# A change to a kernel

A Trainium2 kernel in raw Bass. Each change is traced through the code before it is run; then its result is given, and at the end why.

## The inputs

The reference program's inputs, by name, type and shape:

~~~text
x: float32 [16, 112, 112, 96]
L0_conv_qkv_w: float32 [96, 288]
L0_conv_qkv_b: float32 [288]
L0_conv_proj_w: float32 [96, 96]
L0_conv_proj_b: float32 [96]
L0_conv_rel_bias: float32 [169, 3]
L0_conv_ln1_g: float32 [96]
L0_conv_ln1_b: float32 [96]
L0_conv_ln2_g: float32 [96]
L0_conv_ln2_b: float32 [96]
L0_conv_fc1_w: float32 [96, 384]
L0_conv_fc1_b: float32 [384]
L0_conv_fc2_w: float32 [384, 96]
L0_conv_fc2_b: float32 [96]
L1_conv_dw_kernel: float32 [3, 3, 1, 96]
L1_conv_dw_bias: float32 [96]
L1_conv_pw_kernel: float32 [1, 1, 96, 96]
L1_conv_pw_bias: float32 [96]
L1_conv_gamma: float32 [96]
L1_conv_beta: float32 [96]
L1_conv_moving_mean: float32 [96]
L1_conv_moving_var: float32 [96]
~~~

## The kernel

This version passes the check below. Parts that the changes do not touch are left out, as marked.

~~~python
from contextlib import ExitStack
import numpy as np
import concourse.bass as bass
from concourse import mybir
ALU = mybir.AluOpType
ACT = mybir.ActivationFunctionType
F32 = mybir.dt.float32
AX_X = mybir.AxisListType.X
WS, SHIFT = 7, 3
NT = WS * WS
HW, C, HEADS = 112, 96, 3
HD = C // HEADS
NWIN = HW // WS
TOK = WS * HW
PT_ = WS * NWIN
HALF = TOK // 2
HID = 4 * C
MC = HID // 128
PAIRS = NWIN // 2
PAIR = 64 + NT
SLOTS = HEADS * PAIRS
QUADS = PAIRS // 2
HALVES = ((0, 4), (4, 3))
SCALE = float(HD) ** -0.5
PACKED = ((("q", 1), ("q", 2), ("q", 0), ("k", 0)), (("q", 0), ("k", 0), ("q", 1), ("q", 2)))
HEAD_OF = ((1, 0), (2, 2), (0, 1))
ROWS_OF = ((0, 0), (1, 3), (2, 2))
APART = 2
LN_EPS, BN_EPS = 1e-4, 1e-3
MASKED = -100.0
MAP_W = HW + 2
AREA = 10
AREAS = 6
TOP_ROWS, LOW_ROWS = 5, 2
ACT_NORM = HALVES[0][1]
BIAS_LOADS = NT + 1
UNROLL = 4
def swin_conv_kernel(nc, x, qkv_w, qkv_b, proj_w, proj_b, rel_bias_rt, ln1_g, ln1_b, ln2_g, ln2_b,
                     fc1_w, fc1_b, fc2_w, fc2_b, dw_kernel, dw_bias, pw_kernel, pw_bias, gamma, beta,
                     moving_mean, moving_var, eye, rolled_eye, mask, head_blocks, out):
    B = x.shape[0]
    NS = B * NWIN
    x_chunks = x.rearrange("b h (c j) f -> (b h c) (j f)", j=WS)
    out_rows = out.rearrange("b h w f -> (b h) w f")
    def nth(strip, tiles, tile):
        if strip > NS - 1:
            return tiles * NS
        return tiles * strip + tile + 1
    def wait(eng, sem, count):
        if count <= 0:
            return
        eng.wait_ge(sem, count)
    def has(strip):
        return 0 <= strip < NS
    def steps(eng, step, first=-2):
        for t in range(first, NS + 4):
            step(t, t % UNROLL)
    def area_of_strip(s):
        image, k = divmod(s, NWIN)
        if k == 0:
            return (4 + image % 2) * AREA
        return (3 if k == NWIN - 1 else k % 3) * AREA
    def area_below_strip(s):
        image, k = divmod(s, NWIN)
        return area_of_strip(image * NWIN + (k + 1) % NWIN)
    with ExitStack() as ctx:
        def sb(name, *shape):
            return ctx.enter_context(nc.sbuf_tensor(name, list(shape), F32))
        def sem(name):
            return ctx.enter_context(nc.semaphore(name))
        ident = sb("ident", 128, 128)
        roll = sb("roll", PT_, PT_)
# ... lines 73 to 77 left out
        w1 = sb("w1", C, HID)
        w2 = sb("w2", 128, MC, C)
        wpw = sb("wpw", C + 1, C)
# ... lines 81 to 86 left out
        table_load = sb("table_load", 1, 2)
        x_in = sb("x_in", PT_, 4, WS, C)
        xn = sb("xn", PT_, WS, C)
        x1 = sb("x1", PT_, WS, C)
        x1n = sb("x1n", PT_, WS, C)
# ... lines 92 to 98 left out
        probT = sb("probT", PAIR, HEADS, QUADS, PAIR)
        attnT = sb("attnT", C + 1, NT, NWIN)
        x1T = sb("x1T", C, TOK)
        hT = sb("hT", 128, MC, TOK)
        acc = sb("acc", C + 1, 2, WS, HW)
# ... lines 104 to 111 left out
        bank = [ctx.enter_context(nc.psum_tensor(f"bank{i}", [128, 512], F32)) for i in range(8)]
# ... lines 113 to 116 left out
        x_loaded = [sem(f"x_loaded{i}") for i in range(4)]
        out_stored = [sem(f"out_stored{i}") for i in range(2)]
        xt_psum, q_psum, k_psum, v_psum = sem("xt_psum"), sem("q_psum"), sem("k_psum"), sem("v_psum")
        s_psum, pt_psum, o_psum, proj_psum = sem("s_psum"), sem("pt_psum"), sem("o_psum"), sem("proj_psum")
        x1t_psum, h_psum, y_psum = sem("x1t_psum"), sem("h_psum"), sem("y_psum")
        pw_psum = sem("pw_psum")
        xt_ready, q_ready, k_copied, exp_done = sem("xt_ready"), sem("q_ready"), sem("k_copied"), sem("exp_done")
        k0_moved, half_scored = sem("k0_moved"), sem("half_scored")
        pt_ready, o_ready, x1t_ready = sem("pt_ready"), sem("o_ready"), sem("x1t_ready")
        h_ready, ymap_ready, out_ready = sem("h_ready"), sem("ymap_ready"), sem("out_ready")
        xn_ready, x1n_ready = sem("xn_ready"), sem("x1n_ready")
        s_biased, max_ready, sum_done, rec_ready = sem("s_biased"), sem("max_ready"), sem("sum_done"), sem("rec_ready")
        v_ready, x1_ready = sem("v_ready"), sem("x1_ready")
# ... lines 130 to 137 left out
        xn_rest, x1n_rest = sem("xn_rest"), sem("x1n_rest")
# ... lines 139 to 144 left out
        rows = x1[0:1].rearrange("p j f -> p (j f)")
# ... lines 146 to 153 left out
        def _(sp):
# ... lines 155 to 170 left out
            for dst, src in ((proj_b_row, proj_b), (pw_b_row, pw_bias), (beta_row, beta),
                             (mean_row, moving_mean)):
                sp.dma_start(dst, src.rearrange("(u f) -> u f", u=1)).then_inc(rows_loaded, 16)
            def load(t, phase):
                s = t + 3
                if not has(s):
                    return
                slot = (phase + 3) % UNROLL
                wait(sp, x1_ready, nth(t - 1, 2, 1))
                image, k = s // NWIN, s % NWIN
                first = (image * HW + k * WS + SHIFT) * NWIN
                wrapped = (image * HW + (k + 1) % NWIN * WS) * NWIN
                top = (WS - SHIFT) * NWIN
                dst = x_in[:, slot].rearrange("p j f -> p (j f)")
                sp.dma_start(dst[0:top], x_chunks[first:first + top]).then_inc(x_loaded[slot], 16)
                sp.dma_start(dst[top:PT_], x_chunks[wrapped:wrapped + PT_ - top]).then_inc(x_loaded[slot], 16)
# ... lines 187 to 198 left out
            def move_keys(t):
                if not has(t + 1):
                    return
                for u, (a, b) in enumerate(((96, 64), (32, 0))):
                    wait(sp, q_ready, nth(t + 1, 2, u))
                    sp.dma_start(k0[b:b + HD, :], qk[a:a + HD, u * HALF:(u + 1) * HALF]).then_inc(k0_moved, 16)
            def step(t, phase):
                load(t, phase)
                move_keys(t)
                store(t, phase)
            load(-3, 1)
            load(-2, 2)
            sp.wait_ge(dve_set, 6)
            sp.dma_start(wproj[C:C + 1], proj_row).then_inc(row_moved, 16)
            sp.wait_ge(dve_set, 11)
            sp.dma_start(wpw[C:C + 1], pw_row).then_inc(row_moved, 16)
            sp.wait_ge(pool_cleared, 1)
# ... lines 216 to 229 left out
        def _(pe):
# ... lines 231 to 252 left out
            def scores(t):
                if not has(t):
                    return
                wait(pe, q_ready, nth(t, 2, 1))
                wait(pe, k_copied, nth(t, 1, 0))
                wait(pe, k0_moved, 32 * (t + 1))
                wait(pe, pt_ready, nth(t - 1, 3, 0))
                wait(pe, ymap_ready, nth(t - 2, 2, 0))
                wait(pe, out_ready, nth(t - 5, 2, 1))
# ... lines 262 to 289 left out
            def queries_keys(t):
                if not has(t + 1):
                    return
                wait(pe, xt_ready, nth(t + 1, 2, 1))
                for u in range(2):
                    pe.matmul(bank[3 + u][:, 0:HALF], wqk[:, u, :], xT[:, u * HALF:(u + 1) * HALF],
                              start=True, stop=True).then_inc(q_psum, 1)
                wait(pe, x1_ready, nth(t - 1, 2, 0))
                for u in range(2):
                    mm = pe.matmul(bank[5][64 * u:64 * u + 64, 0:HALF], wk12[:], xT[:, u * HALF:(u + 1) * HALF],
                                   start=True, stop=True)
                mm.then_inc(k_psum, 1)
            def values(t, i):
                if not has(t + 1):
                    return
                if i == 0:
                    wait(pe, ymap_ready, nth(t - 2, 2, 1))
                else:
                    wait(pe, q_ready, nth(t + 1, 2, 0))
                for q in range(2 * i, 2 * i + 2):
                    for side in range(2):
                        for odd in range(2):
                            w = 4 * q + 2 * odd + side
                            at = (2 * (q % 2) + side) * C
                            mm = pe.matmul(bank[(7, 3)[i]][64 * odd:64 * odd + NT, at:at + C],
                                           xT[:, w * NT:(w + 1) * NT], wv[:], start=True, stop=True)
                mm.then_inc(v_psum, 1)
            def turn_x1(t):
                if not has(t - 1):
                    return
                wait(pe, x1n_rest, nth(t - 1, 1, 0))
                for i, (js, b) in enumerate(((range(4, 7), 0), (range(0, 4), 1))):
                    if i == 1:
                        wait(pe, x1n_ready, nth(t - 1, 1, 0))
                    wait(pe, s_biased, nth(t, 3, i))
                    if not has(t):
                        wait(pe, (pt_ready, ymap_ready)[i], (nth(t - 1, 3, 0), nth(t - 2, 2, 0))[i])
                    for a, j in enumerate(js):
                        mm = pe.transpose(bank[b][0:C, a * PT_:(a + 1) * PT_], x1n[:, j, :], ident[0:PT_, 0:PT_])
                    mm.then_inc(x1t_psum, 1)
            def hidden(t, half):
                if not has(t - 1):
                    return
                for i in range(MC * half, MC * (half + 1)):
                    m = i % MC
                    first, n = ((0, 4), (4, 3))[half]
                    if m == 0:
                        wait(pe, x1t_ready, nth(t - 1, 2, 1 - half))
                    if i == 0:
                        wait(pe, k_copied, nth(t + 1, 1, 0))
                    elif i == 1:
                        wait(pe, x1_ready, nth(t - 1, 2, 1))
                    elif i == 2:
                        wait(pe, x1t_ready, nth(t - 1, 2, 0))
                    else:
                        wait(pe, h_ready, nth(t - 1, 6, i - 3))
                    pe.matmul(bank[(5, 6, 0)[m]][:, 0:n * PT_], w1[:, m * 128:(m + 1) * 128],
                              x1T[:, first * PT_:(first + n) * PT_], start=True, stop=True).then_inc(h_psum, 1)
            def second_layer(t, half):
                if not has(t - 1):
                    return
                first, n = ((0, 4), (4, 3))[half]
                b = (1, 7)[half]
                if half == 0:
                    wait(pe, x1t_ready, nth(t - 1, 2, 1))
                    wait(pe, x1_ready, nth(t - 1, 2, 1))
                else:
                    wait(pe, v_ready, nth(t + 1, 2, 0))
                    wait(pe, ymap_ready, nth(t - 2, 2, 1))
                for a in range(n):
                    pe.matmul(bank[b][0:C, a * PT_:(a + 1) * PT_], x1[:, first + a, :], ident[0:PT_, 0:PT_],
                              is_transpose=True, start=(a == 0), stop=False)
                for m in range(MC):
                    wait(pe, h_ready, nth(t - 1, 6, 3 * half + m))
                    mm = pe.matmul(bank[b][0:C, 0:n * PT_], w2[:, m, :], hT[:, m, first * PT_:(first + n) * PT_],
                                   start=False, stop=(m == MC - 1))
                mm.then_inc(y_psum, 1)
            prob_flat = prob[0:PAIR].rearrange("p a m -> p (a m)")
            def turn_probs(t, h):
                wait(pe, p_ready, nth(t, 3, h))
                if h == 0:
                    wait(pe, h_ready, nth(t - 1, 6, 5))
                elif h == 1:
                    wait(pe, v_ready, nth(t + 1, 2, 1))
                else:
                    wait(pe, out_ready, nth(t - 4, 2, 0))
                    wait(pe, q_ready, nth(t + 1, 2, 1))
                for q in range(QUADS):
                    mm = pe.transpose(bank[(0, 3, 4)[h]][0:PAIR, q * PAIR:(q + 1) * PAIR],
                                      prob_flat[:, (h * PAIRS + 2 * q) * 64:][:, 0:PAIR],
                                      ident[0:PAIR, 0:PAIR])
                mm.then_inc(pt_psum, 1)
            def weigh_values(t, phase, g):
                if g == 0:
                    wait(pe, v_ready, nth(t, 2, 1))
                    wait(pe, h_ready, nth(t - 1, 6, 4))
                wait(pe, pt_ready, nth(t, 3, g))
                for q in range(QUADS):
                    for side in range(2):
                        for odd in range(2):
                            rows = slice(64 * odd, 64 * odd + NT)
                            at = (2 * q + side) * NT
                            h = HEAD_OF[g][q // 2]
                            mm = pe.matmul(bank[5 + odd][h * HD:(h + 1) * HD, at:at + NT],
                                           vw[rows, phase % 2, q, side, h * HD:(h + 1) * HD],
                                           probT[rows, g, q, 64 * side:64 * side + NT], start=True, stop=True)
                if g == HEADS - 1:
                    mm.then_inc(o_psum, 1)
            def turn_x(t):
                if not has(t + 2):
                    return
                wait(pe, xn_ready, nth(t + 2, 1, 0))
                wait(pe, xn_rest, nth(t + 2, 1, 0))
                for i, (js, perm, b) in enumerate(((range(3, 7), ident[0:PT_, 0:PT_], 3), (range(0, 3), roll[:], 4))):
                    wait(pe, pt_ready, nth(t, 3, i + 1))
                    wait(pe, q_ready, nth(t + 1, 2, i))
                    wait(pe, v_ready, nth(t + 1, 2, 1))
                    wait(pe, out_ready, nth(t - 4, 2, 0))
                    for a, j in enumerate(js):
                        mm = pe.transpose(bank[b][0:C, a * PT_:(a + 1) * PT_], xn[:, j, :], perm)
                    mm.then_inc(xt_psum, 1)
            def pointwise(t, phase, i):
                if not has(t - 4):
                    return
                first, n = HALVES[i]
                if not has(t):
                    wait(pe, out_ready, nth(t - 5, 2, i))
                if i == 0:
                    wait(pe, tap_done, nth(t - 4, 9, 8))
                    wait(pe, q_ready, nth(t + 1, 2, 1))
                else:
                    wait(pe, s_biased, nth(t, 3, 2))
                for a in range(n):
                    mm = pe.matmul(bank[(4, 2)[i]][0:HW, a * C:(a + 1) * C], acc[:, phase % 2, first + a, :], wpw[:],
                                   start=True, stop=True)
                mm.then_inc(pw_psum, 1)
            def project(t):
                if not has(t):
                    return
                wait(pe, o_ready, nth(t, 1, 0))
                for i, (first, n, b) in enumerate(((0, 4, 5), (4, 3, 6))):
                    for a in range(n):
                        j = first + a
                        col = j - SHIFT if j >= SHIFT else j - SHIFT + WS
                        mm = pe.matmul(bank[b][0:PT_, a * C:(a + 1) * C],
                                       attnT[:, col * WS:(col + 1) * WS, :], wproj[:],
                                       start=True, stop=True)
                    mm.then_inc(proj_psum, 1)
            def step(t, phase):
                scores(t)
                queries_keys(t)
                values(t, 0)
                values(t, 1)
                turn_x1(t)
                pointwise(t, phase, 0)
                hidden(t, 0)
                hidden(t, 1)
                second_layer(t, 0)
                second_layer(t, 1)
                if has(t):
                    for h in range(HEADS):
                        turn_probs(t, h)
                    for h in range(HEADS):
                        weigh_values(t, phase, h)
                turn_x(t)
                pointwise(t, phase, 1)
                project(t)
            steps(pe, step)
        @block.scalar
        def _(act):
# ... lines 460 to 462 left out
            def exps(t, g):
                if not has(t):
                    return
                wait(act, shifted, nth(t, 3, g))
                p = prob[:, g * PAIRS:(g + 1) * PAIRS, 0:NT]
                act.activation(p, p, ACT.Exp).then_inc(exp_done, 1)
# ... lines 469 to 476 left out
            def keys(t):
                if not has(t + 1):
                    return
                wait(act, s_psum, nth(t, 1, 0))
                wait(act, k_psum, nth(t + 1, 1, 0))
                act.activation(k12[:], bank[5][:, 0:HALF], ACT.Identity, bias=bqkv[:, 2:3]).then_inc(k_copied, 1)
            def outputs(t, phase, i):
                if not has(t - 4):
                    return
                slot = phase % 2
                first, n = HALVES[i]
                if i == 0:
                    wait(act, out_stored[slot], 32 * ((t - 4) // 2))
                wait(act, pw_psum, nth(t - 4, 2, i))
                act.copy(o_tile[:, slot, first:first + n],
                         bank[(4, 2)[i]][0:HW, 0:n * C].rearrange("p (r f) -> p r f", r=n)).then_inc(out_ready, 1)
            def normalise(which, s, dst, src, ready):
                b = ln[which]
                wait(act, scale_ready[which], nth(s, 1, 0))
                for j in range(ACT_NORM):
                    last = act.activation(dst[:, j], src[:, j], ACT.Identity, bias=b["offset"][:, j:j + 1],
                                          scale=b["rstd"][:, j:j + 1])
                last.then_inc(ready, 1)
            def x1_turned(t):
                if not has(t - 1):
                    return
                wait(act, h_psum, nth(t - 2, 6, 5))
                for i, (first, n, b) in enumerate(((4, 3, 0), (0, 4, 1))):
                    wait(act, x1t_psum, nth(t - 1, 2, i))
                    act.copy(x1T[:, first * PT_:(first + n) * PT_], bank[b][0:C, 0:n * PT_]).then_inc(x1t_ready, 1)
            def gelus(t):
                if not has(t - 1):
                    return
                wait(act, y_psum, nth(t - 2, 2, 1))
                for i in range(2 * MC):
                    half, m = i // MC, i % MC
                    first, n = ((0, 4), (4, 3))[half]
                    wait(act, h_psum, nth(t - 1, 6, i))
                    act.activation(hT[:, m, first * PT_:(first + n) * PT_], bank[(5, 6, 0)[m]][:, 0:n * PT_],
                                   ACT.Gelu_apprx_tanh, bias=bfc1[:, m:m + 1]).then_inc(h_ready, 1)
            def probs_turned(t, h):
                if not has(t):
                    return
                wait(act, o_psum, nth(t - 1, 1, 0))
                wait(act, pt_psum, nth(t, 3, h))
                act.copy(probT[:, h].rearrange("p q n -> p (q n)"), bank[(0, 3, 4)[h]][0:PAIR, 0:QUADS * PAIR])\
                    .then_inc(pt_ready, 1)
            def attention_out(t):
                if not has(t):
                    return
                wait(act, proj_psum, nth(t - 1, 2, 1))
                wait(act, o_psum, nth(t, 1, 0))
                far = (WS - SHIFT) * WS
                slots = attnT[0:C].rearrange("p n (q o s) -> p o q s n", q=QUADS, o=2)
                outs = [bank[5 + odd][0:C, 0:PAIRS * NT].rearrange("p (q s n) -> p q s n", q=QUADS, s=2)
                        for odd in range(2)]
                for odd in range(2):
                    act.copy(slots[:, odd, :, :, 0:far], outs[odd][:, :, :, 0:far])
                shifted_slots = attnT[0:C].rearrange("p n (q k) -> p q k n", q=QUADS)
                act.copy(shifted_slots[:, :, 1:3, far:], outs[0][:, :, :, far:])
                act.copy(shifted_slots[:, :, 3, far:], outs[1][:, :, 0, far:])
                act.copy(shifted_slots[:, 1:QUADS, 0, far:], outs[1][:, 0:QUADS - 1, 1, far:])
                act.copy(shifted_slots[:, 0, 0, far:], outs[1][:, QUADS - 1, 1, far:]).then_inc(o_ready, 1)
            def x_turned(t, i):
                if not has(t + 2):
                    return
                first, n, b = ((0, 4, 3), (4, 3, 4))[i]
                wait(act, v_psum, nth(t + 1, 2, 1))
                wait(act, xt_psum, nth(t + 2, 2, i))
                src = bank[b][0:C, 0:n * PT_].rearrange("p (n w) -> p n w", w=NWIN)
                dst = xT[:].rearrange("p (w n) -> p n w", w=NWIN)[:, first * WS:(first + n) * WS, :]
                act.copy(dst, src).then_inc(xt_ready, 1)
            def into_map(t, half):
                if not has(t - 1):
                    return
                s = t - 1
                first, n = ((0, 4), (4, 3))[half]
                if half == 0:
                    wait(act, tap_done, nth(t - 4, 9, 8))
                area = area_of_strip(s)
                if s % NWIN == NWIN - 1:
                    parts = [(0, 4, area + 2), (4, 3, area + 7)]
                else:
                    parts = [(0, 7, area + 2)]
                parts.append((5, 2, area_below_strip(s)))
                wait(act, y_psum, nth(s, 2, half))
                src = bank[(1, 7)[half]][0:C, 0:n * PT_].rearrange("p (j r c) -> p j r c", j=n, r=WS)
                for r0, nr, row in parts:
                    dst = ymap[:, row:row + nr, 1:1 + HW].rearrange("p r (c j) -> p j r c", j=WS)
                    last = act.activation(dst[:, first:first + n], src[:, :, r0:r0 + nr, :], ACT.Relu,
                                          bias=cols[:, 4:5])
                last.then_inc(ymap_ready, 1)
            def step(t, phase):
                if has(t - 1):
                    act.activation(table_load[:, 1:2], table_load[:, 0:1], ACT.Gelu_apprx_tanh)
                queries(t)
                keys(t)
                if has(t - 1):
                    wait(act, x1t_psum, nth(t - 2, 2, 1))
                    normalise(1, t - 1, x1n, x1, x1n_ready)
                x1_turned(t)
                outputs(t, phase, 0)
                gelus(t)
                for g in range(3):
                    exps(t, g)
                if has(t + 2):
                    wait(act, xt_psum, nth(t + 1, 2, 1))
                    normalise(0, t + 2, xn, x_in[:, (phase + 2) % UNROLL], xn_ready)
                into_map(t, 0)
                for h in range(HEADS):
                    probs_turned(t, h)
                into_map(t, 1)
                attention_out(t)
                outputs(t, phase, 1)
                x_turned(t, 0)
                x_turned(t, 1)
            steps(act, step)
        @block.vector
        def _(dve):
# ... lines 596 to 598 left out
            for b in (0, 1, 2, 3, 7):
# ... lines 600 to 707 left out
            def values(t, phase, i):
                if not has(t + 1):
                    return
                wait(dve, o_psum, nth(t - 1, 1, 0))
                wait(dve, v_psum, nth(t + 1, 2, i))
                dve.tensor_copy(vw[:, (phase + 1) % 2, 2 * i:2 * i + 2].rearrange("p q s f -> p (q s f)"),
                                bank[(7, 3)[i]][:, 0:4 * C]).then_inc(v_ready, 1)
            def norm_stats(which, s, src, eps):
                b = ln[which]
                for j in range(WS):
                    last = dve.bn_stats(b["stats"][:, j], src[:, j])
                last.then_inc(stats_done[which], 1)
                st = b["stats"]
                wait(dve, stats_done[which], nth(s, 1, 0))
                dve.tensor_tensor(b["sum"][:], st[:, :, 1], st[:, :, 4], ALU.add)
                dve.tensor_tensor(b["diff"][:], st[:, :, 1], st[:, :, 4], ALU.subtract)
                dve.tensor_tensor(b["dev"][:], st[:, :, 2], st[:, :, 5], ALU.add).then_inc(parts_done[which], 1)
                wait(dve, parts_done[which], nth(s, 1, 0))
                dve.tensor_scalar(b["minus_mean"][:], b["sum"][:], -0.5, None, ALU.mult)
                dve.scalar_tensor_tensor(out=b["between"][:], in0=b["diff"][:], scalar=0.25, in1=b["diff"][:],
                                         op0=ALU.mult, op1=ALU.mult)
                dve.tensor_scalar(b["within"][:], b["dev"][:], 1.0 / C, eps, ALU.mult, ALU.add)\
                    .then_inc(halves_done[which], 1)
                wait(dve, halves_done[which], nth(s, 1, 0))
                dve.tensor_tensor(b["var_eps"][:], b["between"][:], b["within"][:], ALU.add)\
                    .then_inc(ln_ready[which], 1)
            def norm_x(t, phase):
                if not has(t + 2):
                    return
                slot = (phase + 2) % UNROLL
                wait(dve, xn_ready, nth(t + 1, 1, 0))
                wait(dve, xn_rest, nth(t + 1, 1, 0))
                wait(dve, x_loaded[slot], 32 * ((t + 2) // UNROLL + 1))
                norm_stats(0, t + 2, x_in[:, slot], LN_EPS)
            def add_x(t, phase):
                if not has(t):
                    return
                wait(dve, y_psum, nth(t - 1, 2, 1))
                wait(dve, x1n_ready, nth(t - 1, 1, 0))
                wait(dve, x1n_rest, nth(t - 1, 1, 0))
                for i, (first, n, b) in enumerate(((0, 4, 5), (4, 3, 6))):
                    wait(dve, proj_psum, nth(t, 2, i))
                    js = slice(first, first + n)
                    dve.tensor_tensor(x1[:, js], bank[b][0:PT_, 0:n * C].rearrange("p (j f) -> p j f", j=n),
                                      x_in[:, phase, js], ALU.add).then_inc(x1_ready, 1)
                wait(dve, x1_ready, nth(t, 2, 1))
                norm_stats(1, t, x1, LN_EPS)
            def step(t, phase):
                for g in range(3):
                    add_bias(t, phase, g)
                for g in range(3):
                    find_max(t, g)
                tap(t, phase, 0)
                tap(t, phase, 1)
                values(t, phase, 0)
                tap(t, phase, 2)
                values(t, phase, 1)
                norm_x(t, phase)
                if t == -1:
                    build_table()
                tap(t, phase, 3)
                for g in range(3):
                    add_up(t, g)
                for i in range(4, 9):
                    tap(t, phase, i)
                add_x(t, phase)
            steps(dve, step)
        @block.gpsimd
        def _(pool):
            pool.memset(bias0, 0.0).then_inc(pool_cleared, 1)
            pool.memset(minus_half[:], -0.5)
            pool.memset(table_load[:], 0.0)
# ... lines 780 to 799 left out
            def root(which, s):
                b = ln[which]
                wait(pool, ln_ready[which], nth(s, 1, 0))
                pool.tensor_tensor(b["rstd"][:], b["var_eps"][:], minus_half[0:PT_], ALU.pow)\
                    .then_inc(rstd_done[which], 1)
                wait(pool, rstd_done[which], nth(s, 1, 0))
                pool.tensor_tensor(b["offset"][:], b["minus_mean"][:], b["rstd"][:], ALU.mult)\
                    .then_inc(scale_ready[which], 1)
            def rest(which, dst, src, done):
                b = ln[which]
                for j in range(ACT_NORM, WS):
                    last = pool.tensor_scalar(dst[:, j], src[:, j], b["minus_mean"][:, j:j + 1],
                                              b["rstd"][:, j:j + 1], ALU.add, ALU.mult)
                last.then_inc(done, 1)
            def step(t, phase):
                if has(t - 1):
                    root(1, t - 1)
                    wait(pool, x1t_psum, nth(t - 2, 2, 1))
                    rest(1, x1n, x1, x1n_rest)
                for g in range(3):
                    shift(t, g)
                if has(t + 2):
                    root(0, t + 2)
                for g in range(3):
                    divide(t, g)
                if has(t + 2):
                    wait(pool, xt_psum, nth(t + 1, 2, 1))
                    rest(0, xn, x_in[:, (phase + 2) % UNROLL], xn_rest)
            steps(pool, step)
_F = "float32"
_BLOCK = "L0_conv_"
_CONV = "L1_conv_"
_INS = ([_BLOCK + n for n in ("qkv_w", "qkv_b", "proj_w", "proj_b", "rel_bias", "ln1_g", "ln1_b", "ln2_g", "ln2_b",
# ... lines 833 to 853 left out
    first, second = slice(0, NT), slice(64, 64 + NT)
# ... lines 855 to 859 left out
def kernel(**inputs):
# ... lines 861 to 864 left out
    def give(name, a):
        a = np.ascontiguousarray(a)
        arrays[name] = a
        args.append(nc.dram_tensor(name, a.shape, mybir.dt.from_np(a.dtype), kind="ExternalInput").ap())
# ... lines 869 to 884 left out
    args.append(nc.dram_tensor("out_0", shape, F32, kind="ExternalOutput").ap())
# ... lines 886 to 889 left out
~~~

## The check

Each version is built for the chip and then run in the instruction-level simulator with its race detector on. The run must end, and the outputs must be finite and agree with the reference within bounds. A version can fail by a data race, a semaphore race, a deadlock, NaN or inf, wrong values, a read of memory that it has not written, or a refusal by the build. The simulator fills memory that was never written with NaN and refuses most reads of bytes that still belong to an earlier tile.

## Change 1, to the kernel above

~~~diff
--- before.py
+++ after.py
@@ -52,7 +52,7 @@
         eng.wait_ge(sem, count)
     def has(strip):
         return 0 <= strip < NS
-    def steps(eng, step, first=-2):
+    def steps(eng, step, first=-3):
         for t in range(first, NS + 4):
             step(t, t % UNROLL)
     def area_of_strip(s):
@@ -87,7 +87,7 @@
         table_load = sb("table_load", 1, 2)
         x_in = sb("x_in", PT_, 4, WS, C)
         xn = sb("xn", PT_, WS, C)
-        x1 = sb("x1", PT_, WS, C)
+        x1 = sb("x1", PT_, 2, WS, C)
         x1n = sb("x1n", PT_, WS, C)
         o_tile = sb("o_tile", HW, 2, WS, C)
         xT = sb("xT", C, TOK)
@@ -142,7 +142,7 @@
         qkv_raw = hT[0:C, 2, C:4 * C]
         proj_row = hT[0:1, 2, 4 * C:5 * C]
         w1_raw = x1T[:, 0:HID]
-        rows = x1[0:1].rearrange("p j f -> p (j f)")
+        rows = x1[0:1, 0].rearrange("p j f -> p (j f)")
         proj_b_row, pw_b_row, beta_row, mean_row = (
             rows[:, i * C:(i + 1) * C] for i in range(4))
         scratch = x1n[0:1].rearrange("p j f -> p (j f)")
@@ -172,11 +172,11 @@
                              (mean_row, moving_mean)):
                 sp.dma_start(dst, src.rearrange("(u f) -> u f", u=1)).then_inc(rows_loaded, 16)
             def load(t, phase):
-                s = t + 3
+                s = t + 4
                 if not has(s):
                     return
-                slot = (phase + 3) % UNROLL
-                wait(sp, x1_ready, nth(t - 1, 2, 1))
+                slot = phase
+                wait(sp, x1_ready, nth(t, 2, 1))
                 image, k = s // NWIN, s % NWIN
                 first = (image * HW + k * WS + SHIFT) * NWIN
                 wrapped = (image * HW + (k + 1) % NWIN * WS) * NWIN
@@ -203,9 +203,10 @@
                     wait(sp, q_ready, nth(t + 1, 2, u))
                     sp.dma_start(k0[b:b + HD, :], qk[a:a + HD, u * HALF:(u + 1) * HALF]).then_inc(k0_moved, 16)
             def step(t, phase):
-                load(t, phase)
                 move_keys(t)
                 store(t, phase)
+                load(t, phase)
+            load(-4, 0)
             load(-3, 1)
             load(-2, 2)
             sp.wait_ge(dve_set, 6)
@@ -256,9 +257,10 @@
                 wait(pe, q_ready, nth(t, 2, 1))
                 wait(pe, k_copied, nth(t, 1, 0))
                 wait(pe, k0_moved, 32 * (t + 1))
-                wait(pe, pt_ready, nth(t - 1, 3, 0))
-                wait(pe, ymap_ready, nth(t - 2, 2, 0))
-                wait(pe, out_ready, nth(t - 5, 2, 1))
+                wait(pe, o_ready, nth(t - 1, 1, 0))
+                wait(pe, h_ready, nth(t - 2, 6, 5))
+                if t < 2:
+                    wait(pe, xt_ready, nth(t + 1, 2, 1))
                 def score(g, w):
                     u = w // PAIRS
                     r = ROWS_OF[g][u]
@@ -292,9 +294,9 @@
                     return
                 wait(pe, xt_ready, nth(t + 1, 2, 1))
                 for u in range(2):
+                    wait(pe, ymap_ready, nth(t - 2, 2, u))
                     pe.matmul(bank[3 + u][:, 0:HALF], wqk[:, u, :], xT[:, u * HALF:(u + 1) * HALF],
                               start=True, stop=True).then_inc(q_psum, 1)
-                wait(pe, x1_ready, nth(t - 1, 2, 0))
                 for u in range(2):
                     mm = pe.matmul(bank[5][64 * u:64 * u + 64, 0:HALF], wk12[:], xT[:, u * HALF:(u + 1) * HALF],
                                    start=True, stop=True)
@@ -302,28 +304,27 @@
             def values(t, i):
                 if not has(t + 1):
                     return
-                if i == 0:
-                    wait(pe, ymap_ready, nth(t - 2, 2, 1))
-                else:
-                    wait(pe, q_ready, nth(t + 1, 2, 0))
+                wait(pe, x1_ready, nth(t - 1, 2, i))
                 for q in range(2 * i, 2 * i + 2):
                     for side in range(2):
                         for odd in range(2):
                             w = 4 * q + 2 * odd + side
                             at = (2 * (q % 2) + side) * C
-                            mm = pe.matmul(bank[(7, 3)[i]][64 * odd:64 * odd + NT, at:at + C],
+                            mm = pe.matmul(bank[6 + i][64 * odd:64 * odd + NT, at:at + C],
                                            xT[:, w * NT:(w + 1) * NT], wv[:], start=True, stop=True)
                 mm.then_inc(v_psum, 1)
             def turn_x1(t):
                 if not has(t - 1):
                     return
                 wait(pe, x1n_rest, nth(t - 1, 1, 0))
-                for i, (js, b) in enumerate(((range(4, 7), 0), (range(0, 4), 1))):
-                    if i == 1:
+                for i, (js, b) in enumerate(((range(4, 7), 2), (range(0, 4), 5))):
+                    if i == 0:
+                        wait(pe, s_biased, nth(t, 3, 2))
+                        if not has(t):
+                            wait(pe, h_ready, nth(t - 2, 6, 5))
+                    else:
                         wait(pe, x1n_ready, nth(t - 1, 1, 0))
-                    wait(pe, s_biased, nth(t, 3, i))
-                    if not has(t):
-                        wait(pe, (pt_ready, ymap_ready)[i], (nth(t - 1, 3, 0), nth(t - 2, 2, 0))[i])
+                        wait(pe, k_copied, nth(t + 1, 1, 0))
                     for a, j in enumerate(js):
                         mm = pe.transpose(bank[b][0:C, a * PT_:(a + 1) * PT_], x1n[:, j, :], ident[0:PT_, 0:PT_])
                     mm.then_inc(x1t_psum, 1)
@@ -336,28 +337,25 @@
                     if m == 0:
                         wait(pe, x1t_ready, nth(t - 1, 2, 1 - half))
                     if i == 0:
-                        wait(pe, k_copied, nth(t + 1, 1, 0))
+                        wait(pe, xt_ready, nth(t + 2, 2, 1))
                     elif i == 1:
-                        wait(pe, x1_ready, nth(t - 1, 2, 1))
-                    elif i == 2:
                         wait(pe, x1t_ready, nth(t - 1, 2, 0))
-                    else:
+                    elif i > 2:
                         wait(pe, h_ready, nth(t - 1, 6, i - 3))
-                    pe.matmul(bank[(5, 6, 0)[m]][:, 0:n * PT_], w1[:, m * 128:(m + 1) * 128],
+                    pe.matmul(bank[(1, 2, 5)[m]][:, 0:n * PT_], w1[:, m * 128:(m + 1) * 128],
                               x1T[:, first * PT_:(first + n) * PT_], start=True, stop=True).then_inc(h_psum, 1)
             def second_layer(t, half):
                 if not has(t - 1):
                     return
                 first, n = ((0, 4), (4, 3))[half]
-                b = (1, 7)[half]
+                b = (3, 4)[half]
                 if half == 0:
-                    wait(pe, x1t_ready, nth(t - 1, 2, 1))
-                    wait(pe, x1_ready, nth(t - 1, 2, 1))
+                    wait(pe, pt_ready, nth(t, 3, 2))
                 else:
-                    wait(pe, v_ready, nth(t + 1, 2, 0))
-                    wait(pe, ymap_ready, nth(t - 2, 2, 1))
+                    wait(pe, o_ready, nth(t, 1, 0))
+                wait(pe, out_ready, nth(t - 4, 2, half))
                 for a in range(n):
-                    pe.matmul(bank[b][0:C, a * PT_:(a + 1) * PT_], x1[:, first + a, :], ident[0:PT_, 0:PT_],
+                    pe.matmul(bank[b][0:C, a * PT_:(a + 1) * PT_], x1[:, (t - 1) % 2, first + a, :], ident[0:PT_, 0:PT_],
                               is_transpose=True, start=(a == 0), stop=False)
                 for m in range(MC):
                     wait(pe, h_ready, nth(t - 1, 6, 3 * half + m))
@@ -367,22 +365,26 @@
             prob_flat = prob[0:PAIR].rearrange("p a m -> p (a m)")
             def turn_probs(t, h):
                 wait(pe, p_ready, nth(t, 3, h))
-                if h == 0:
-                    wait(pe, h_ready, nth(t - 1, 6, 5))
-                elif h == 1:
-                    wait(pe, v_ready, nth(t + 1, 2, 1))
+                if h < 2:
+                    wait(pe, v_ready, nth(t + 1, 2, h))
+                    if not has(t + 1):
+                        wait(pe, x1_ready, nth(t - 1, 2, h))
                 else:
                     wait(pe, out_ready, nth(t - 4, 2, 0))
-                    wait(pe, q_ready, nth(t + 1, 2, 1))
+                    if not has(t - 4):
+                        wait(pe, q_ready, nth(t + 1, 2, 0))
                 for q in range(QUADS):
-                    mm = pe.transpose(bank[(0, 3, 4)[h]][0:PAIR, q * PAIR:(q + 1) * PAIR],
+                    mm = pe.transpose(bank[(6, 7, 3)[h]][0:PAIR, q * PAIR:(q + 1) * PAIR],
                                       prob_flat[:, (h * PAIRS + 2 * q) * 64:][:, 0:PAIR],
                                       ident[0:PAIR, 0:PAIR])
                 mm.then_inc(pt_psum, 1)
             def weigh_values(t, phase, g):
                 if g == 0:
                     wait(pe, v_ready, nth(t, 2, 1))
-                    wait(pe, h_ready, nth(t - 1, 6, 4))
+                    wait(pe, xt_ready, nth(t + 2, 2, 0))
+                    wait(pe, out_ready, nth(t - 4, 2, 1))
+                    if not has(t - 4):
+                        wait(pe, q_ready, nth(t + 1, 2, 1))
                 wait(pe, pt_ready, nth(t, 3, g))
                 for q in range(QUADS):
                     for side in range(2):
@@ -390,7 +392,7 @@
                             rows = slice(64 * odd, 64 * odd + NT)
                             at = (2 * q + side) * NT
                             h = HEAD_OF[g][q // 2]
-                            mm = pe.matmul(bank[5 + odd][h * HD:(h + 1) * HD, at:at + NT],
+                            mm = pe.matmul(bank[(4, 0)[odd]][h * HD:(h + 1) * HD, at:at + NT],
                                            vw[rows, phase % 2, q, side, h * HD:(h + 1) * HD],
                                            probT[rows, g, q, 64 * side:64 * side + NT], start=True, stop=True)
                 if g == HEADS - 1:
@@ -400,11 +402,10 @@
                     return
                 wait(pe, xn_ready, nth(t + 2, 1, 0))
                 wait(pe, xn_rest, nth(t + 2, 1, 0))
-                for i, (js, perm, b) in enumerate(((range(3, 7), ident[0:PT_, 0:PT_], 3), (range(0, 3), roll[:], 4))):
-                    wait(pe, pt_ready, nth(t, 3, i + 1))
-                    wait(pe, q_ready, nth(t + 1, 2, i))
-                    wait(pe, v_ready, nth(t + 1, 2, 1))
-                    wait(pe, out_ready, nth(t - 4, 2, 0))
+                for i, (js, perm, b) in enumerate(((range(3, 7), ident[0:PT_, 0:PT_], 0), (range(0, 3), roll[:], 1))):
+                    wait(pe, s_biased, nth(t, 3, i))
+                    if t < 0:
+                        wait(pe, xt_ready, nth(t + 1, 2, i))
                     for a, j in enumerate(js):
                         mm = pe.transpose(bank[b][0:C, a * PT_:(a + 1) * PT_], xn[:, j, :], perm)
                     mm.then_inc(xt_psum, 1)
@@ -412,22 +413,20 @@
                 if not has(t - 4):
                     return
                 first, n = HALVES[i]
-                if not has(t):
-                    wait(pe, out_ready, nth(t - 5, 2, i))
                 if i == 0:
                     wait(pe, tap_done, nth(t - 4, 9, 8))
-                    wait(pe, q_ready, nth(t + 1, 2, 1))
-                else:
-                    wait(pe, s_biased, nth(t, 3, 2))
+                wait(pe, q_ready, nth(t + 1, 2, i))
+                if not has(t + 1):
+                    wait(pe, ymap_ready, nth(t - 2, 2, i))
                 for a in range(n):
-                    mm = pe.matmul(bank[(4, 2)[i]][0:HW, a * C:(a + 1) * C], acc[:, phase % 2, first + a, :], wpw[:],
+                    mm = pe.matmul(bank[3 + i][0:HW, a * C:(a + 1) * C], acc[:, phase % 2, first + a, :], wpw[:],
                                    start=True, stop=True)
                 mm.then_inc(pw_psum, 1)
             def project(t):
                 if not has(t):
                     return
                 wait(pe, o_ready, nth(t, 1, 0))
-                for i, (first, n, b) in enumerate(((0, 4, 5), (4, 3, 6))):
+                for i, (first, n, b) in enumerate(((0, 4, 6), (4, 3, 7))):
                     for a in range(n):
                         j = first + a
                         col = j - SHIFT if j >= SHIFT else j - SHIFT + WS
@@ -440,20 +439,20 @@
                 queries_keys(t)
                 values(t, 0)
                 values(t, 1)
+                pointwise(t, phase, 0)
+                pointwise(t, phase, 1)
+                turn_x(t)
                 turn_x1(t)
-                pointwise(t, phase, 0)
-                hidden(t, 0)
-                hidden(t, 1)
-                second_layer(t, 0)
-                second_layer(t, 1)
                 if has(t):
                     for h in range(HEADS):
                         turn_probs(t, h)
                     for h in range(HEADS):
                         weigh_values(t, phase, h)
-                turn_x(t)
-                pointwise(t, phase, 1)
+                hidden(t, 0)
                 project(t)
+                hidden(t, 1)
+                second_layer(t, 0)
+                second_layer(t, 1)
             steps(pe, step)
         @block.scalar
         def _(act):
@@ -489,7 +488,7 @@
                     wait(act, out_stored[slot], 32 * ((t - 4) // 2))
                 wait(act, pw_psum, nth(t - 4, 2, i))
                 act.copy(o_tile[:, slot, first:first + n],
-                         bank[(4, 2)[i]][0:HW, 0:n * C].rearrange("p (r f) -> p r f", r=n)).then_inc(out_ready, 1)
+                         bank[3 + i][0:HW, 0:n * C].rearrange("p (r f) -> p r f", r=n)).then_inc(out_ready, 1)
             def normalise(which, s, dst, src, ready):
                 b = ln[which]
                 wait(act, scale_ready[which], nth(s, 1, 0))
@@ -501,7 +500,7 @@
                 if not has(t - 1):
                     return
                 wait(act, h_psum, nth(t - 2, 6, 5))
-                for i, (first, n, b) in enumerate(((4, 3, 0), (0, 4, 1))):
+                for i, (first, n, b) in enumerate(((4, 3, 2), (0, 4, 5))):
                     wait(act, x1t_psum, nth(t - 1, 2, i))
                     act.copy(x1T[:, first * PT_:(first + n) * PT_], bank[b][0:C, 0:n * PT_]).then_inc(x1t_ready, 1)
             def gelus(t):
@@ -512,14 +511,14 @@
                     half, m = i // MC, i % MC
                     first, n = ((0, 4), (4, 3))[half]
                     wait(act, h_psum, nth(t - 1, 6, i))
-                    act.activation(hT[:, m, first * PT_:(first + n) * PT_], bank[(5, 6, 0)[m]][:, 0:n * PT_],
+                    act.activation(hT[:, m, first * PT_:(first + n) * PT_], bank[(1, 2, 5)[m]][:, 0:n * PT_],
                                    ACT.Gelu_apprx_tanh, bias=bfc1[:, m:m + 1]).then_inc(h_ready, 1)
             def probs_turned(t, h):
                 if not has(t):
                     return
                 wait(act, o_psum, nth(t - 1, 1, 0))
                 wait(act, pt_psum, nth(t, 3, h))
-                act.copy(probT[:, h].rearrange("p q n -> p (q n)"), bank[(0, 3, 4)[h]][0:PAIR, 0:QUADS * PAIR])\
+                act.copy(probT[:, h].rearrange("p q n -> p (q n)"), bank[(6, 7, 3)[h]][0:PAIR, 0:QUADS * PAIR])\
                     .then_inc(pt_ready, 1)
             def attention_out(t):
                 if not has(t):
@@ -528,7 +527,7 @@
                 wait(act, o_psum, nth(t, 1, 0))
                 far = (WS - SHIFT) * WS
                 slots = attnT[0:C].rearrange("p n (q o s) -> p o q s n", q=QUADS, o=2)
-                outs = [bank[5 + odd][0:C, 0:PAIRS * NT].rearrange("p (q s n) -> p q s n", q=QUADS, s=2)
+                outs = [bank[(4, 0)[odd]][0:C, 0:PAIRS * NT].rearrange("p (q s n) -> p q s n", q=QUADS, s=2)
                         for odd in range(2)]
                 for odd in range(2):
                     act.copy(slots[:, odd, :, :, 0:far], outs[odd][:, :, :, 0:far])
@@ -540,7 +539,7 @@
             def x_turned(t, i):
                 if not has(t + 2):
                     return
-                first, n, b = ((0, 4, 3), (4, 3, 4))[i]
+                first, n, b = ((0, 4, 0), (4, 3, 1))[i]
                 wait(act, v_psum, nth(t + 1, 2, 1))
                 wait(act, xt_psum, nth(t + 2, 2, i))
                 src = bank[b][0:C, 0:n * PT_].rearrange("p (n w) -> p n w", w=NWIN)
@@ -560,43 +559,46 @@
                     parts = [(0, 7, area + 2)]
                 parts.append((5, 2, area_below_strip(s)))
                 wait(act, y_psum, nth(s, 2, half))
-                src = bank[(1, 7)[half]][0:C, 0:n * PT_].rearrange("p (j r c) -> p j r c", j=n, r=WS)
+                src = bank[(3, 4)[half]][0:C, 0:n * PT_].rearrange("p (j r c) -> p j r c", j=n, r=WS)
                 for r0, nr, row in parts:
                     dst = ymap[:, row:row + nr, 1:1 + HW].rearrange("p r (c j) -> p j r c", j=WS)
                     last = act.activation(dst[:, first:first + n], src[:, :, r0:r0 + nr, :], ACT.Relu,
                                           bias=cols[:, 4:5])
                 last.then_inc(ymap_ready, 1)
             def step(t, phase):
-                if has(t - 1):
-                    act.activation(table_load[:, 1:2], table_load[:, 0:1], ACT.Gelu_apprx_tanh)
                 queries(t)
                 keys(t)
-                if has(t - 1):
-                    wait(act, x1t_psum, nth(t - 2, 2, 1))
-                    normalise(1, t - 1, x1n, x1, x1n_ready)
-                x1_turned(t)
+                exps(t, 0)
+                exps(t, 1)
                 outputs(t, phase, 0)
-                gelus(t)
-                for g in range(3):
-                    exps(t, g)
-                if has(t + 2):
-                    wait(act, xt_psum, nth(t + 1, 2, 1))
-                    normalise(0, t + 2, xn, x_in[:, (phase + 2) % UNROLL], xn_ready)
-                into_map(t, 0)
-                for h in range(HEADS):
-                    probs_turned(t, h)
-                into_map(t, 1)
-                attention_out(t)
+                exps(t, 2)
                 outputs(t, phase, 1)
                 x_turned(t, 0)
                 x_turned(t, 1)
+                x1_turned(t)
+                for h in range(HEADS):
+                    probs_turned(t, h)
+                if has(t - 1):
+                    act.activation(table_load[:, 1:2], table_load[:, 0:1], ACT.Gelu_apprx_tanh)
+                attention_out(t)
+                gelus(t)
+                if has(t + 1):
+                    act.activation(table_load[:, 1:2], table_load[:, 0:1], ACT.Exp)
+                if has(t + 3):
+                    wait(act, xt_psum, nth(t + 2, 2, 1))
+                    normalise(0, t + 3, xn, x_in[:, (phase + 3) % UNROLL], xn_ready)
+                into_map(t, 0)
+                if has(t):
+                    wait(act, x1t_psum, nth(t - 1, 2, 1))
+                    normalise(1, t, x1n, x1[:, t % 2], x1n_ready)
+                into_map(t, 1)
             steps(act, step)
         @block.vector
         def _(dve):
             dve.memset(attnT[C:C + 1], 1.0)
             dve.memset(acc[C:C + 1], 1.0)
             dve.memset(ones, 1.0).then_inc(dve_set, 1)
-            for b in (0, 1, 2, 3, 7):
+            for b in (0, 1, 2, 6, 7):
                 last = dve.memset(bank[b][:], 0.0)
             last.then_inc(dve_cleared, 1)
             dve.memset(ymap[:], 0.0).then_inc(dve_cleared, 1)
@@ -711,7 +713,7 @@
                 wait(dve, o_psum, nth(t - 1, 1, 0))
                 wait(dve, v_psum, nth(t + 1, 2, i))
                 dve.tensor_copy(vw[:, (phase + 1) % 2, 2 * i:2 * i + 2].rearrange("p q s f -> p (q s f)"),
-                                bank[(7, 3)[i]][:, 0:4 * C]).then_inc(v_ready, 1)
+                                bank[6 + i][:, 0:4 * C]).then_inc(v_ready, 1)
             def norm_stats(which, s, src, eps):
                 b = ln[which]
                 for j in range(WS):
@@ -732,45 +734,45 @@
                 dve.tensor_tensor(b["var_eps"][:], b["between"][:], b["within"][:], ALU.add)\
                     .then_inc(ln_ready[which], 1)
             def norm_x(t, phase):
-                if not has(t + 2):
-                    return
-                slot = (phase + 2) % UNROLL
-                wait(dve, xn_ready, nth(t + 1, 1, 0))
-                wait(dve, xn_rest, nth(t + 1, 1, 0))
-                wait(dve, x_loaded[slot], 32 * ((t + 2) // UNROLL + 1))
-                norm_stats(0, t + 2, x_in[:, slot], LN_EPS)
+                s = t + 3
+                if not has(s):
+                    return
+                slot = (phase + 3) % UNROLL
+                wait(dve, xn_ready, nth(s - 1, 1, 0))
+                wait(dve, xn_rest, nth(s - 1, 1, 0))
+                wait(dve, x_loaded[slot], 32 * (s // UNROLL + 1))
+                norm_stats(0, s, x_in[:, slot], LN_EPS)
             def add_x(t, phase):
                 if not has(t):
                     return
-                wait(dve, y_psum, nth(t - 1, 2, 1))
+                wait(dve, y_psum, nth(t - 2, 2, 1))
                 wait(dve, x1n_ready, nth(t - 1, 1, 0))
                 wait(dve, x1n_rest, nth(t - 1, 1, 0))
-                for i, (first, n, b) in enumerate(((0, 4, 5), (4, 3, 6))):
+                for i, (first, n, b) in enumerate(((0, 4, 6), (4, 3, 7))):
                     wait(dve, proj_psum, nth(t, 2, i))
                     js = slice(first, first + n)
-                    dve.tensor_tensor(x1[:, js], bank[b][0:PT_, 0:n * C].rearrange("p (j f) -> p j f", j=n),
+                    dve.tensor_tensor(x1[:, t % 2, js], bank[b][0:PT_, 0:n * C].rearrange("p (j f) -> p j f", j=n),
                                       x_in[:, phase, js], ALU.add).then_inc(x1_ready, 1)
                 wait(dve, x1_ready, nth(t, 2, 1))
-                norm_stats(1, t, x1, LN_EPS)
+                norm_stats(1, t, x1[:, t % 2], LN_EPS)
             def step(t, phase):
                 for g in range(3):
                     add_bias(t, phase, g)
                 for g in range(3):
                     find_max(t, g)
                 tap(t, phase, 0)
-                tap(t, phase, 1)
                 values(t, phase, 0)
-                tap(t, phase, 2)
                 values(t, phase, 1)
-                norm_x(t, phase)
                 if t == -1:
                     build_table()
-                tap(t, phase, 3)
                 for g in range(3):
                     add_up(t, g)
-                for i in range(4, 9):
+                for i in range(1, 7):
                     tap(t, phase, i)
                 add_x(t, phase)
+                norm_x(t, phase)
+                tap(t, phase, 7)
+                tap(t, phase, 8)
             steps(dve, step)
         @block.gpsimd
         def _(pool):
@@ -812,19 +814,18 @@
                                               b["rstd"][:, j:j + 1], ALU.add, ALU.mult)
                 last.then_inc(done, 1)
             def step(t, phase):
-                if has(t - 1):
-                    root(1, t - 1)
-                    wait(pool, x1t_psum, nth(t - 2, 2, 1))
-                    rest(1, x1n, x1, x1n_rest)
                 for g in range(3):
                     shift(t, g)
-                if has(t + 2):
-                    root(0, t + 2)
                 for g in range(3):
                     divide(t, g)
-                if has(t + 2):
-                    wait(pool, xt_psum, nth(t + 1, 2, 1))
-                    rest(0, xn, x_in[:, (phase + 2) % UNROLL], xn_rest)
+                if has(t):
+                    root(1, t)
+                    wait(pool, x1t_psum, nth(t - 1, 2, 1))
+                    rest(1, x1n, x1[:, t % 2], x1n_rest)
+                if has(t + 3):
+                    root(0, t + 3)
+                    wait(pool, xt_psum, nth(t + 2, 2, 1))
+                    rest(0, xn, x_in[:, (phase + 3) % UNROLL], xn_rest)
             steps(pool, step)
 _F = "float32"
 _BLOCK = "L0_conv_"
~~~

### Trace

1. Hunks in order.
 - `steps` starts at -3; `x1` gets two slots; `rows` takes slot 0.
 - SP: `load` fetches t+4 into slot `phase` after `x1_ready` of t, runs last in the step, with one more preload.
 - `scores`: new waits. `queries_keys`: waits `ymap_ready` per half; the `x1_ready` wait goes.
 - `values`: banks 6, 7. `turn_x1`: 2, 5. `hidden`: 1, 2, 5. `second_layer`: 3, 4.
 - `turn_probs`: 6, 7, 3. `weigh_values`: 4, 0. `turn_x`: 0, 1. `pointwise`: 3, 4, its `out_ready` wait removed. `project`: 6, 7.
 - ACT, DVE, Pool: matching banks, new step orders, normalisation of x one step earlier; DVE clears banks 0, 1, 2, 6, 7.

2. Preloads: do slots agree? `load(-4, 0)` gives s=0 slot 0, `load(-3, 1)` s=1 slot 1, `load(-2, 2)` s=2 slot 2. A step at t=-1 has phase 3 and loads s=3 into slot 3. The SP loop's start is left out; the passing code preloads -3 and -2, so a loop from -1 fits both versions. For s=4, t=0, slot 0 waits `nth(0, 2, 1)` = 2 on `x1_ready`, after `add_x(0)` has read it. `add_x(0)` follows `x1n` work of earlier strips only, and strip 0's `xn` was consumed through `turn_x(-2)` long before. This closes.

3. Two slots of `x1`: `add_x(t)` overwrites strip t-2's slot. Its readers on other engines are `second_layer(t-1)`, covered by `y_psum` of t-2, and `normalise`/`rest`, covered by `x1n_ready` and `x1n_rest` of t-1. For t=2 the first is `nth(0, 2, 1)` = 2. Closed.

4. Statistics buffers of LN: `norm_x(t)` writes for s=t+3 after `xn_ready` and `xn_rest` of t+2, done in the previous step. At t=-3, s=0: counts are 0 and the wait is skipped. ACT's `normalise(0, 0)` runs at t=-3 and `turn_x(-2)` takes it. Its overwrite of `xn` waits `xt_psum` of t+2. Closed.

5. Is there a cycle within a step? PE at t: `values` needs `x1_ready` of t-1, from the previous DVE step. DVE then passes `values`, `add_up`, and Pool's `divide` feeds `turn_probs`. ACT runs `exps`, `outputs`, `x_turned`, `x1_turned`, `probs_turned`, `attention_out`, then `gelus`; PE runs the producers in `pointwise`, `turn_x`, `turn_x1`, `turn_probs`, `weigh_values`, `hidden`. `project` stands between hidden halves and needs only `o_ready`, signalled before `gelus`. `add_x` needs `project`, then ACT's `normalise(1, t)` follows. No cycle in the printed lines; the left-out functions (`queries`, `tap`, `shift` and others) are not judged.

6. Banks 6 and 7: `values` after `add_x(t-1)`; `turn_probs` after `v_ready` of t+1 (at t=NS-1, `x1_ready` of t-1); `project` after `weigh_values` waited all `pt_ready`. Closed.

7. Banks 0, 1, 2, 5. `turn_x` waits `s_biased` per head. `weigh_values` waits `xt_ready` of t+2 for bank 0; at t=NS-2, with no `turn_x`, the `p_ready` chain covers the bias read. `hidden` m=0 waits `xt_ready`, m=1 waits `x1t_ready` count 1, m=2 is behind the m=0 wait for count 2. `scores` waits `o_ready` of t-1 for bank 0 and `h_ready` of t-2 for 1 and 2; at t=0, `xt_ready` of strip 1. `turn_x1` at t=NS waits `h_ready` of NS-2. Closed.

8. Banks 3 and 4 in the steady state. `queries_keys` waits `ymap_ready` of t-2, half u, covering `second_layer(t-1)`. `pointwise(t, i)` waits `q_ready` of t+1. `turn_probs` h=2 and `weigh_values` wait `out_ready` of t-4. `second_layer` waits `pt_ready` (bank 3) or `o_ready` (bank 4), and `out_ready`. Each user is covered.

9. The tail of banks 3 and 4: what orders one `pointwise` after another when nothing lies between? The removed lines were `if not has(t): wait(pe, out_ready, nth(t - 5, 2, i))`. The loop runs to t=NS+3.
 - t=NS: strip NS-4 goes into bank 3; `second_layer(NS)` waits its `out_ready`, then `into_map(NS)` signals `ymap_ready` 2·NS.
 - t=NS+1: `pointwise` writes strip NS-3 into bank 3 after `ymap_ready` of NS-1. Safe. `second_layer` returns, since `has(NS)` is false.
 - t=NS+2: `pointwise` writes strip NS-2 into bank 3. Its waits are `tap_done` of NS-2, `q_ready` 2·NS (long met), and `ymap_ready` with `nth(NS, ...)` = 2·NS (already met). `scores`, `queries_keys`, `values`, `turn_x`, `turn_x1`, `hidden` all return at `has`.

10. Does a wait cover ACT's `outputs(NS+1)` copy of bank 3, `bank[3 + i][0:HW, 0:n * C]`? Only `out_ready` signals it, and PE's last such wait was in `second_layer(NS)` for strip NS-4. `ymap_ready` precedes that copy on ACT's queue. `tap_done` of NS-2 comes from DVE. `tap` is left out, but `acc` has two slots, so tap NS-2 reuses the slot of NS-4; an accumulator guard there, on `pw_psum` or even `out_ready`, would name NS-4 rather than NS-3. No printed line makes DVE await strip NS-3's copy.

11. The accesses are the same partitions and columns of bank 3: PE writes columns 0 to 4·96 on 112 partitions, ACT reads them. Bank 4 (i=1) is the same, and t=NS+3 repeats both against strip NS-2. The Trainium skill's PSUM page states that a TensorE write and a ScalarE read of one bank and quadrant at once are a collision, to be guarded by semaphores. The tap delay usually separates them in time, but a delay is not an order.

12. Weighing: slots, LN buffers, the steady-state banks and queue order close. The unordered overwrite of banks 3 and 4 at t=NS+2 and NS+3 remains, on every schedule without an ordering edge, with only the unseen `tap` able to supply one. The forecast is a data race in the drain of the pipeline.

Verdict before the run: it fails with a data race (chance of passing: 14 in 100).

### Result

The version failed with a data race.

~~~text
PsumBankConflict: PSUM bank conflict (core 0): PE WRITE(bank6) and the earlier DVE READ(bank6) both use PSUM bank 6, partitions 0-31, and nothing orders them: the earlier instruction is DVE instruction #72 and engine PE is only synchronized with DVE instructions through #71.
Prior Instruction I-81689 : DVE TensorCopy wait:S[v_psum]>=1 out=[dt.float32@vw_set:[[1536, 128], [1, 384]]] in=[dt.float32@bank6_set:[[512, 128], [1, 384]]]  update:S[v_ready]++1
Current Instruction I-2827 :  PE Matmult out=[dt.float32@bank6_set:[[512, 49], [1, 96]]] in=[dt.float32@wv_set:[[96, 96], [1, 96]], dt.float32@xT_set:[[784, 96], [1, 49]]] start_tensor_calc=True stop_tensor_calc=True tile_size=(128, 64) tile_position=(0, 0) 
~~~

## Trying a fix

PE's matmul reads `wv` and `xT` and writes bank 6, so it is `values(t, 0)`. It is unordered after DVE's copy of bank 6 into `vw`, DVE instruction #72; PE is synchronized only through #71. Change 1 puts strips 0 and 1 into bank 6 at t=-1 and t=0, and left `x1_ready` as the guard. At t=0 its count is `nth(-1, 2, 0)` = -1, so `wait` returns; from t=1 `add_x(t - 1)` covers the copy. Half 1 in bank 7 computes 0 and also skips. `values` must wait for `v_ready` of strip t, half i: 1 and 2 at t=0. That spot orders both banks directly. The same missing reader wait is step 9's drain fault: `pointwise` at NS+2 and NS+3 needs `out_ready` of strip t-5.

~~~diff
--- before.py
+++ after.py
@@ -305,4 +305,5 @@
                 if not has(t + 1):
                     return
+                wait(pe, v_ready, nth(t, 2, i))
                 wait(pe, x1_ready, nth(t - 1, 2, i))
                 for q in range(2 * i, 2 * i + 2):
@@ -419,4 +420,5 @@
                 if not has(t + 1):
                     wait(pe, ymap_ready, nth(t - 2, 2, i))
+                    wait(pe, out_ready, nth(t - 5, 2, i))
                 for a in range(n):
                     mm = pe.matmul(bank[3 + i][0:HW, a * C:(a + 1) * C], acc[:, phase % 2, first + a, :], wpw[:],
~~~

`v_ready` for strip t is signalled in DVE step t-1, whose inputs PE produced in its own step t-1, so the new wait closes no cycle. At t=-1 both counts are at most 0. `out_ready` of strip t-5 comes from ACT's preceding step, likewise without a cycle. The other printed bank uses recount as ordered. What remains is the left-out code: staging buffers touched earlier now, `build_table`, and the taps on both sides of `add_x`. A pass is more likely than not. Chance of passing: 80 in 100.

The patched version passed the check.

The pass confirms that the bank 6 report is gone and that no further fault showed. The patched version was not run on a chip. The patch cures the fault. From t=1 the `v_ready` wait adds no order, since `add_x(t - 1)` follows that copy in DVE's queue. The `out_ready` hunk was not run alone, and "is step 9's drain fault" says more than was shown, because the left-out `tap` may order it.

## Why change 1 failed

The deciding rule is in the Trainium skill's PSUM page: a TensorE write and a VectorE read of one bank and quadrant at once is a collision, which the hardware does not arbitrate.

In the passing kernel, `turn_x(-1)` held `wait(pe, v_ready, nth(t + 1, 2, 1))`, count 2, ahead of PE's step t=0. The change removed it, and no `turn_probs` runs at t=-1 to take its place.

A run on a chip would end with an error and mostly wrong data in the copy if the two overlap; whether timing brings that about was not run.

The trace in hindsight. The forecast of a data race was right. Its place was wrong: steps 9 to 11 chose the drain of banks 3 and 4, while the message reports bank 6 in the prologue.

Step 6 is false: "`values` after `add_x(t-1)`" with "Closed" fails at t=0, where no wait is issued. It checked the end of the loop but not its start. Step 12 inherits this.

The drain fault is likely real: at t=NS+2 the printed `ymap_ready` count 2·NS is already met. No run reported it, and the left-out `tap` leaves it open. The patched version does not have it: the second hunk waits `out_ready` with `nth(t - 5, 2, i)`, at t=NS+2 `nth(NS-3, 2, i)`.

To carry over. When a change swaps the semaphore that guards a buffer, here a PSUM bank, compute the new count for the first trips as well as the last. Where `nth` yields zero or less the wait vanishes, so look for another path that orders the accesses, and list what removed waits had covered there.
